# A change to a kernel

A Trainium2 kernel in raw Bass. Each change is traced through the code before it is run; then its result is given, and at the end why.

## The inputs

The reference program's inputs, by name, type and shape:

~~~text
x: float32 [8, 512, 256]
cond_256: float32 [8, 64]
L0_cond_q_right: float32 [4, 64]
L0_cond_spectral_gate: float32 [1, 1, 1, 64]
L0_ffn_W_in: float32 [256, 256]
L0_ffn_b_in: float32 [256]
L0_ffn_W_gate: float32 [256, 8]
L0_ffn_b_gate: float32 [8]
L0_ffn_W1: float32 [8, 256, 1024]
L0_ffn_b1: float32 [8, 1024]
L0_ffn_W2: float32 [8, 1024, 256]
L0_ffn_b2: float32 [8, 256]
L0_ffn_W_out: float32 [256, 256]
L0_ffn_b_out: float32 [256]
~~~

## The kernel

This version passes the check below. Parts that the changes do not touch are left out, as marked.

~~~python
import concourse.bass as bass
from concourse import mybir
from contextlib import ExitStack
def moe_program(nc, x, cond, q_right, gate, W_in, b_in, W_gate, b_gate, W1, b1, W2, b2, W_out, b_out, out):
    f32, f16, bf16, i32 = mybir.dt.float32, mybir.dt.float16, mybir.dt.bfloat16, mybir.dt.int32
    ALU, ACT, AX = mybir.AluOpType, mybir.ActivationFunctionType, mybir.AxisListType
    P = 128
    N, D = x.shape
    E, _, F = W1.shape
    KD, KF = D // P, F // P
    NT = N // P
    K = 2
    TS = 256
    H = TS // P
    NTILE = (K * N + E * (TS - 1)) // TS
    NA = NTILE * H
    CH = D // 4
    NCOND = cond.shape[0]
    XG = 4
    NG = NT // XG
    NP = NT // 2
# ... lines 22 to 28 stand in the diff
        def sb(name, shape, dt):
            return ctx.enter_context(nc.sbuf_tensor(name, shape, dt))
        def sem(name):
            return ctx.enter_context(nc.semaphore(name))
        bank = [ctx.enter_context(nc.psum_tensor(f"bank{i}", [P, 512], f32)) for i in range(8)]
        FB = [bank[i] for i in (0, 1, 6, 7)]
        XB = [bank[i] for i in (2, 3)]
        YB = [bank[i] for i in (4, 5)]
        LB = [bank[i] for i in (6, 7)]
        TB = [bank[i] for i in (2, 3)]
        ZB = [bank[i] for i in (0, 1, 4, 5)]
        w1s = sb("w1s", [P, E, 2, KD, F], f16)
        w2s = sb("w2s", [P, E, 2, KF, D], f16)
        ident = sb("ident", [P, P], f32)
        ones = sb("ones", [P, P], f32)
        ones16 = sb("ones16", [P, P], f16)
        ones3 = sb("ones3", [3, P], bf16)
        before = sb("before", [P, P], f16)
# ... lines 47 to 68 left out
        bT = sb("bT", [P, E * KF + KD], f32)
# ... lines 70 to 72 left out
        def cut1(at, n, pattern, **sizes):
            return front1[:, at:at + n].rearrange(pattern, **sizes)
# ... lines 75 to 81 stand in the diff
        b3f = front1[0:3, 12544:12544 + 3 * D].rearrange("p (q d) -> p q d", q=3)
        b3r = front1[0:3, 13312:13312 + 3 * D // 2].bitcast(bf16).rearrange("p (q d) -> p q d", q=3)
        bin3 = front1[0:3, 13696:13696 + D].bitcast(bf16)
        xt_sb = cut2(0, NT * D, "p (i t k c) -> p i t k c", t=2, k=KD, c=P)
        xt_t = cut2(0, NT * D, "p (t k c) -> p t k c", k=KD, c=P)
# ... lines 87 to 94 left out
        mx = sb("mx", [P, 6, NT], f32)
        route = sb("route", [P, K, NT], f32)
        cnt = sb("cnt", [P, 8, E], f32)
        cnti = sb("cnti", [P, 2, E], i32)
        order_i = sb("order_i", [P, E], i32)
# ... lines 100 to 103 left out
        sloti = sb("sloti", [P, 3, K, NT], i32)
        slot16 = sb("slot16", [P, 2, K, NT], f16)
        ptmp = sb("ptmp", [P, NA], f32)
        dmap = sb("dmap", [P, NA], f32)
        dst = sb("dst", [P, NA], i32)
        src = sb("src", [P, 2, NA], i32)
# ... lines 110 to 126 stand in the diff
        h12 = sb("h12", [P, E, 2], f32)
        kk = sb("kk", [P, 6, E], f32)
# ... lines 129 to 143 stand in the diff
        raw2 = region[:, RR + RAW:RR + 2 * RAW].rearrange("p (k d) -> p k d", k=KF)
        ohb = region[:, 0:K * P * NT // 2].bitcast(f16).rearrange("p (k b c q) -> p k b c q", k=K, c=P, q=2)
        oha = region[:, 4096:4096 + K * NA * NT].bitcast(f16).rearrange("p (k b s c q) -> p k b s c q", k=K, s=2, c=NA,
                                                                        q=2)
        CT = 2
# ... lines 149 to 159 left out
        s_x = [sem(f"x_loaded{i}") for i in range(NG)]
# ... lines 161 to 173 left out
        s_we = sem("weff_copied")
        s_wgp = sem("gate_product")
        s_wg = sem("gate_copied")
# ... lines 177 to 179 left out
        s_zpr, s_zc, s_zsq = sem("z_product"), sem("z_copied"), sem("z_squared")
# ... lines 181 to 185 left out
        s_ord = sem("expert_order_ready")
# ... lines 187 to 193 left out
        s_zm = sem("z_norm_max_product")
        s_sq1, s_sq2 = sem("w1_squared"), sem("w2_squared")
# ... lines 196 to 206 stand in the diff
        s_yp, s_ys = sem("y_product"), sem("y_ready")
        s_sc = [sem(f"rows_scattered{i}") for i in range(2)]
# ... lines 209 to 221 left out
        z_t = zbuf.rearrange("(t p) d -> p t d", p=P)
# ... lines 223 to 229 left out
        def later(i, n):
            return not isinstance(i, int) or i >= n
        GT = NT * P * K // TS // E
# ... lines 233 to 247 left out
        def _(sp):
            for half in range(2):
                rows = slice(half * CH, (half + 1) * CH)
                with nc.allow_non_contiguous_dma(reason="a few hundred words, one per channel"):
                    sp.dma_start(qsrc[rows, 0:4], q_right.rearrange("c q -> q c")).then_inc(s_q, 16)
                    sp.dma_start(qsrc[rows, 4:4 + NCOND], cond.rearrange("c q -> q c")).then_inc(s_q, 16)
                    sp.dma_start(qsrc[rows, 4 + NCOND:5 + NCOND], gate.rearrange("c q -> q c")).then_inc(s_q, 16)
            sp.dma_start(winr[:], W_in.rearrange("(k p) n -> p k n", p=P)).then_inc(s_win, 16)
            sp.dma_start(b3f[:, 0, :], b_in.partition_broadcast(3)).then_inc(s_win, 16)
            sp.dma_start(xin[:, 0:XG], x_t[:, 0:XG, :]).then_inc(s_x[0], 16)
            sp.dma_start(wgr[:], W_gate.rearrange("(k p) n -> p k n", p=P)).then_inc(s_small, 16)
            sp.dma_start(brow[0:E * KF, :], b1.rearrange("e (c p) -> (e c) p", p=P)).then_inc(s_small, 16)
            sp.dma_start(brow[E * KF:E * KF + KD, :], b_in.rearrange("(k p) -> k p", p=P)).then_inc(s_small, 16)
            sp.dma_start(bgr[:], b_gate.rearrange("(a e) -> a e", a=1)).then_inc(s_small, 16)
            for g in range(1, NG):
# ... lines 263 to 279 stand in the diff
                sp.dma_start(xall[:, t], x_t[:, t, :]).then_inc(s_xf, 16)
            sp.wait_ge(s_sc[0], 16 * H * ((NTILE + 1) // 2))
            sp.wait_ge(s_sc[1], 16 * H * (NTILE // 2))
            def load(i, slot):
                sp.wait_ge(s_z, i - (SL - 1))
                sp.dma_start(yin[:, slot], y_t[:, bass.ds(i * CT, CT)]).then_inc(s_yi[slot], 16)
            def store(i):
                sp.wait_ge(s_o, i + 1)
                sp.dma_start(out_t[:, bass.ds(i * CT, CT), :], xall[:, bass.ds(i * CT, CT)]).then_inc(s_st, 16)
            for i in range(SL):
                sp.dma_start(yin[:, i], y_t[:, i * CT:(i + 1) * CT]).then_inc(s_yi[i], 16)
# ... lines 291 to 296 left out
            sp.wait_ge(s_st, 16 * NS)
        @block.gpsimd
        def _(pool):
            chain = [0]
            def link(ins):
                chain[0] += 1
                ins.then_inc(s_pc, 1)
                pool.wait_ge(s_pc, chain[0])
# ... lines 305 to 325 left out
            g.iota(pad_row[:], [[P, NA]], base=K * N + 1, channel_multiplier=1,
                   allow_small_or_imprecise_dtypes=True)
# ... lines 328 to 335 stand in the diff
                pool.wait_ge(s_s, j + 1)
                hx = hf[:, 0:1]
                u, low, k2, k3, k4, k5 = (kk[:, i, j:j + 1] for i in range(6))
                link(g.tensor_copy(h12[:, j, :], hw[:, j, :]))
# ... lines 340 to 346 stand in the diff
                link(g.tensor_scalar(cbits[:, :, 1, j:j + 1], cbits[:, :, 0, j:j + 1], float(1 << 23), None,
                                     ALU.mult))
                g.tensor_tensor(b1p[:, j, :], bT[:, 0:E * KF].rearrange("p (e c) -> p e c", e=E)[
                    :, bass.ds(e, 1), :].rearrange("p e c -> p (e c)"),
                    cbits[:, 2, 1, j:j + 1].bitcast(f32).to_broadcast([P, KF]), ALU.mult).then_inc(s_tab, 1)
            def gather(a):
                for h in range(H):
                    at = src[:, 1, a * H + h:a * H + h + 1]
                    g.indirect_dma_start(out=gx[:, a % 2, h, :], out_offset=None, in_=zbuf,
                                         in_offset=bass.IndirectOffsetOnAxis(ap=at, axis=0)).then_inc(s_g[a % 2], 16)
# ... lines 357 to 366 left out
            gather(1)
            pool.wait_ge(s_ho, 1)
# ... lines 369 to 375 stand in the diff
                if a:
                    scatter(a - 1)
            scatter(NTILE - 1)
            def add_bias(i, slot, j):
                t = bass.ds(i * CT, CT)
                g.tensor_tensor(xall[:, t], xall[:, t], boutb[:].unsqueeze(1).to_broadcast([P, CT, D]),
                                ALU.add).then_inc(s_xb, 1)
# ... lines 383 to 386 left out
        def _(act):
# ... lines 388 to 397 left out
                s.activation(ex[:, t], dl[:, t], ACT.Exp).then_inc(s_exp, 1)
            def z_out(i):
# ... lines 400 to 411 stand in the diff
                             ACT.Square, accum_out=wss[:, 0:1]).then_inc(s_sq1, 1)
            def w2_squares(j):
                act.wait_ge(s_w2, 32 * (j + 1))
                s.activation(w2s[:, j, 0].rearrange("p k f -> p (k f)"), raw2.rearrange("p k f -> p (k f)"),
                             ACT.Square, accum_out=wss[:, 1:2]).then_inc(s_sq2, 1)
            def piece(j, i):
                act.wait_ge(s_s, j + 1)
                raw, high, _, scale = quarter(j, i)
                s.activation(high, raw, ACT.Copy, scale=scale).then_inc(s_wh, 1)
            def copy_logits(g):
                act.wait_ge(s_lgp, g + 1)
                s.activation(lgt[:, g], LB[g][:], ACT.Copy).then_inc(s_lgc, 1)
            for i in range(NP // 2):
                copy_xt(i)
# ... lines 426 to 433 stand in the diff
                z_out(i)
                z_squares(i - 1)
# ... lines 436 to 439 left out
                if i >= 12:
                    piece(0, i - 12)
# ... lines 442 to 451 stand in the diff
                    act.wait_ge(s_tab, j + 1)
                for b in range(4):
                    act.wait_ge(s_mp, a * 4 + (b + 1))
                    if a:
                        act.wait_ge(s_mq, a * 4 + (b - 3))
                    for c in range(2):
                        f = 2 * b + c
                        m = s.activation(midf[:, b, c * TS:(c + 1) * TS], FB[b][:, c * TS:(c + 1) * TS], ACT.Relu,
# ... lines 460 to 467 stand in the diff
                        w2_squares(j + 1)
# ... lines 469 to 476 stand in the diff
                act.wait_ge(s_zp, i + 1)
                if later(i, 2):
                    act.wait_ge(s_op, i - 1)
                s.activation(zt[:, par].rearrange("p t k c -> p (t k c)"), bank[par][:], ACT.Copy).then_inc(s_zt, 1)
            def scale_first(i, slot, j):
# ... lines 482 to 484 left out
                for t in range(CT):
                    m = s.activation(y1r[:, slot % 2, t, :], yin[:, slot, t, 0, :], ACT.Copy,
                                     scale=route[:, 0, bass.ds(i * CT + t, 1)])
# ... lines 488 to 493 left out
        def _(dve):
            v = nc.vector
            chain = [0]
            def link(ins):
                chain[0] += 1
                ins.then_inc(s_dc, 1)
                dve.wait_ge(s_dc, chain[0])
# ... lines 501 to 506 left out
            v.tensor_scalar(nrm[:, 0, :], nrm[:, 2, :], 1e-8, None, ALU.add).then_inc(s_n2, 1)
            LQ = [[0, -1, -2, -3], [1, 0, -3, 2], [2, 3, 0, -1], [3, -2, 1, 0]]
            RQ = [[0, 1, 2, 3], [-1, 0, -3, 2], [-2, 3, 0, -1], [-3, -2, 1, 0]]
            for table, first, signs in ((lq, 4, LQ), (rq, 0, RQ)):
                for i in range(4):
                    for j in range(4):
                        q = signs[i][j]
                        last = v.tensor_scalar(table[:, i, j:j + 1], qsrc[:, first + abs(q):first + abs(q) + 1],
                                               -1.0 if q < 0 else 1.0, None, ALU.mult)
            last.then_inc(s_lr, 1)
# ... lines 517 to 533 left out
            for half in range(2):
                rows = slice(half * CH, (half + 1) * CH)
                for k in range(KD):
                    last = v.tensor_tensor(rt[rows, k, :].rearrange("p (i c) -> p i c", i=4),
                                           bc(mask[rows, :].unsqueeze(1), [CH, 4, CH]),
                                           bc(coef[rows, 2 * k + half, :].unsqueeze(2), [CH, 4, CH]), ALU.mult)
            last.then_inc(s_rt, 1)
            dve.wait_ge(s_btp, 1)
            v.tensor_copy(bT[:], bank[7][:, 0:E * KF + KD]).then_inc(s_bt, 1)
            dve.wait_ge(s_bt, 1)
            v.tensor_copy(binrep[:], bc(bT[:, E * KF:E * KF + KD].unsqueeze(2), [P, KD, P])).then_inc(s_rep, 1)
# ... lines 545 to 553 left out
            v.tensor_copy(bin3[:, D:2 * D], bin3[:, 0:D]).then_inc(s_b3, 1)
            def powers(j, at):
                dve.wait_ge(s_sp, j + 1)
                link(v.tensor_copy(wn[:, j], at))
                link(v.tensor_scalar(hw[:, j], wn[:, j].bitcast(i32), 24, None, ALU.logical_shift_right))
                link(v.tensor_scalar(hk[:, j], hw[:, j], -1.0, 204.0, ALU.mult, ALU.add))
                v.tensor_scalar(s12[:, j], hk[:, j], 23, None, ALU.logical_shift_left).then_inc(s_s, 1)
                dve.wait_ge(s_s, j + 1)
            def piece(j, i):
                raw, high, low, scale = quarter(j, i)
# ... lines 564 to 580 stand in the diff
                t = slice(g * LT, (g + 1) * LT)
                ie = bc(iota_e[:].unsqueeze(1), T3)
                def wide(i):
                    return bc(mx[:, i, t].unsqueeze(2), T3)
                dve.wait_ge(s_lgt, g + 1)
                link(v.tensor_tensor(lg[:, t].rearrange("p (q b) e -> p q b e", q=LQ4),
                                     LB[g][:].rearrange("p (b q e) -> p q b e", b=LT // LQ4, q=LQ4)[:, :, :, 0:E],
                                     bc(bg[:].unsqueeze(1).unsqueeze(1), [P, LQ4, LT // LQ4, E]), ALU.add))
                link(v.tensor_reduce(mx[:, 0, t], lg[:, t], AX.X, ALU.max))
                v.tensor_tensor(dl[:, t], lg[:, t], wide(0), ALU.subtract).then_inc(s_ml, 1)
                dve.wait_ge(s_ml, g + 1)
# ... lines 592 to 597 stand in the diff
                link(v.tensor_tensor(t3[:, t], pr[:, t], wide(2), ALU.is_equal))
                link(v.tensor_tensor(t3[:, t], t3[:, t], ie, ALU.mult))
                link(v.tensor_reduce(mx[:, 1, t], t3[:, t], AX.X, ALU.min))
# ... lines 601 to 609 stand in the diff
            link(v.tensor_tensor_scan(incl[:].rearrange("p e t -> p (e t)"), scan_keep[:].rearrange("p e t -> p (e t)"),
                                      TB[0][:, E * NT:2 * E * NT], 0.0, ALU.mult, ALU.add))
            link(v.scalar_tensor_tensor(cnt[:, 0, :], incl[:, :, NT - 1], float(E), iota_e[:], ALU.mult, ALU.subtract))
            link(v.tensor_tensor(pre[:], bc(cnt[:, 0, :].unsqueeze(1), E8), bc(cnt[:, 0, :].unsqueeze(2), E8),
                                 ALU.is_gt))
            link(v.tensor_reduce(cnt[:, 1, :], pre[:], AX.X, ALU.add))
            link(v.tensor_tensor(pick[:], bc(iota_row[:, 0:E].unsqueeze(2), E8), bc(cnt[:, 1, :].unsqueeze(1), E8),
                                 ALU.is_equal))
# ... lines 618 to 623 stand in the diff
            link(v.tensor_copy(cnt[:, 3, :], cnti[:, 1, :]))
            link(v.tensor_tensor(etmp[:], pre[:], bc(cnt[:, 3, :].unsqueeze(1), E8), ALU.mult))
            link(v.tensor_reduce(cnt[:, 4, :], etmp[:], AX.X, ALU.add))
            link(v.tensor_scalar(cnt[:, 5, :], cnt[:, 4, :], float(TS), None, ALU.mult))
            link(v.tensor_tensor(sv[:], sv[:], bc(cnt[:, 5, :].unsqueeze(2), [P, E, NT]), ALU.add))
            link(v.tensor_tensor(ohs[:], oh[:], bc(sv[:].rearrange("p e t -> p t e").unsqueeze(1), [P, K, NT, E]),
                                 ALU.mult))
            link(v.tensor_reduce(slot[:], ohs[:], AX.X, ALU.add))
            link(v.tensor_copy(sloti[:, 0], slot[:]))
# ... lines 633 to 638 stand in the diff
                c = slot16[:, 0, k, :].rearrange("p (b q) -> p b q", q=2)
# ... lines 640 to 648 stand in the diff
            link(v.tensor_tensor(te[:, 0], bc(iota_row[0:1, 0:NTILE].unsqueeze(2), [1, NTILE, E]),
                                 bc(cnt[0:1, 6, :].unsqueeze(1), [1, NTILE, E]), ALU.is_ge))
            link(v.tensor_reduce(te[:, 1, :, 0], te[:, 0], AX.X, ALU.add))
            v.tensor_scalar(tile_e[:], te[:, 1, :, 0], float(E - 1), None, ALU.min).then_inc(s_te, 1)
            link(v.tensor_tensor(etmp[:], pick[:], bc(hf[:, 1:1 + E].unsqueeze(1), E8), ALU.mult))
# ... lines 654 to 660 stand in the diff
            link(v.scalar_tensor_tensor(ptmp[:], dmap[:], 0.0, pad_row[:], ALU.is_equal, ALU.mult))
            link(v.scalar_tensor_tensor(dst[:], dmap[:], -1.0, ptmp[:], ALU.add, ALU.add))
# ... lines 663 to 668 stand in the diff
            v.tensor_reduce(zmax[:, 0:1], zss[:], AX.X, ALU.max).then_inc(s_zn, 1)
            piece(0, 3)
            dve.wait_ge(s_zt1, 1)
            v.tensor_reduce(ztop[:], LB[0][0:1, 0:P], AX.X, ALU.max).then_inc(s_zt2, 1)
# ... lines 673 to 687 stand in the diff
                if a >= 2:
                    dve.wait_ge(s_sc[par], a // 2 * (16 * H))
                for h in range(H):
                    last = v.scalar_tensor_tensor(ysb[:, par, h, :], YB[par][:, h * D:(h + 1) * D],
# ... lines 692 to 694 left out
                last.then_inc(s_ys, 1)
            def tile(a, par, j):
                for b in range(4):
                    dve.wait_ge(s_mf, a * 4 + (b + 1))
                    v.tensor_copy(mids[:, par, 0, b, :], midf[:, b, :]).then_inc(s_mh, 1)
                    dve.wait_ge(s_mh, a * 4 + (b + 1))
# ... lines 701 to 717 stand in the diff
            y_out(NTILE - 1, 0)
            def finish(i, par):
# ... lines 720 to 722 left out
                v.tensor_tensor(xall[:, t], bank[2 + par][:].rearrange("p (t d) -> p t d", t=CT), xall[:, t],
                                ALU.add).then_inc(s_o, 1)
            def mix(i, slot, j):
# ... lines 726 to 729 left out
                for t in range(CT):
                    last = v.scalar_tensor_tensor(ztok[:, slot % 2, t, :], yin[:, slot, t, 1, :],
                                                  route[:, 1, bass.ds(i * CT + t, 1)], y1r[:, slot % 2, t, :],
                                                  ALU.mult, ALU.add)
                last.then_inc(s_z, 1)
# ... lines 735 to 740 left out
        def _(pe):
            mm, tr = nc.tensor.matmul, nc.tensor.transpose
# ... lines 743 to 745 left out
            tr(bank[7][:, 0:NR], brow[:], ident[0:NR, 0:NR]).then_inc(s_btp, 1)
            def x_pair(i):
                g = 2 * i // XG
                pe.wait_ge(s_x[g], 16)
                if i >= 2:
                    pe.wait_ge(s_xt, i - 1)
                for t in range(2):
                    for k in range(KD):
                        last = tr(TB[i % 2][:, (t * KD + k) * P:(t * KD + k + 1) * P],
                                  xin[:, 2 * i + t, k * P:(k + 1) * P], ident[:])
                last.then_inc(s_xtp, 1)
            def logits_half(g):
                pe.wait_ge(s_xt, (g + 1) * NP // 2)
                for k in range(KD):
                    for q in range(LQ4):
                        t = g * LT + q * (LT // LQ4)
                        last = mm(LB[g][q * (P // LQ4):(q + 1) * (P // LQ4), :], wg[:, k, :],
                                  xt_t[:, t:t + LT // LQ4, k, :], start=(k == 0), stop=(k == KD - 1))
                last.then_inc(s_lgp, 1)
            def logits_t(g):
                pe.wait_ge(s_lgc, g + 1)
                for b in range(LT // LQ4):
                    last = tr(LB[g][:, b * P:(b + 1) * P], lgt[:, g, b * P:(b + 1) * P], ident[:])
# ... lines 769 to 775 stand in the diff
                        last = mm(ZB[i % 4][:, t * D:(t + 1) * D], xt_sb[:, i, t, k, :], weff[:, k, :],
                                  start=False, stop=(k == KD - 1), skip_group_check=True)
                last.then_inc(s_zpr, 1)
            def rows_of_slots(k):
                pe.wait_ge(s_ohu, k + 1)
                pe.wait_ge(s_oh, k + 1)
                for t in range(NT):
                    last = mm(bank[7][:, 0:2 * NA], ohb[:, k, t // 2, :, t % 2], oha[:, k, t // 2, :, :, t % 2],
                              start=(k == 0 and t == 0), stop=(k == K - 1 and t == NT - 1))
                last.then_inc(s_ohp, 1)
# ... lines 786 to 789 left out
            for ki in range(KD):
                for kj in range(KD):
                    mm(bank[1][:, ki * D:(ki + 1) * D], rt[:, kj, ki * P:(ki + 1) * P], winr[:, kj, :],
                       start=(kj == 0), stop=(kj == KD - 1))
            for kd in range(KD):
                for kj in range(KD):
                    last = mm(bank[6][:, kd * D:(kd + 1) * D], winr[:, kj, kd * P:(kd + 1) * P], rt[:, kj, :],
                              start=(kj == 0), stop=(kj == KD - 1))
# ... lines 798 to 805 stand in the diff
                    mm(bank[7][:, 128 + ki * E:128 + (ki + 1) * E], wefft[:, kd, ki * P:(ki + 1) * P], wgr[:, kd, :],
                       start=(kd == 0), stop=(kd == KD - 1))
            pe.wait_ge(s_rep, 1)
            for kd in range(KD):
                mm(bank[7][:, 192:192 + E], binrep[:, kd, :], wgr[:, kd, :], start=(kd == 0), stop=False)
            mm(bank[7][:, 192:192 + E], ones[0:1, :], bgr[:], start=False, stop=True).then_inc(s_wgp, 1)
            for i in range(6, 8):
                x_pair(i)
            def norms(j, at):
                pe.wait_ge(s_sq1, j + 1)
                pe.wait_ge(s_sq2, j + 1)
                mm(at, ones[:], wss[:], start=True, stop=True).then_inc(s_sp, 1)
            pe.wait_ge(s_wg, 1)
# ... lines 819 to 821 left out
                x_pair(i)
# ... lines 823 to 829 stand in the diff
                z_pair(i)
                if i == 2:
                    pe.wait_ge(s_m, LG)
# ... lines 833 to 863 stand in the diff
                    for c in range(2):
                        o = FB[b][:, c * TS:(c + 1) * TS]
                        for k in range(KD):
                            w = w1_at(e, 0, k, 2 * b + c)
                            mm(o, w, xs[:, par, 0, k, :], start=(k == 0), stop=False)
                            mm(o, w, xs[:, par, 1, k, :], start=False, stop=False)
                            last = mm(o, w1_at(e, 1, k, 2 * b + c), xs[:, par, 0, k, :], start=False,
# ... lines 871 to 877 stand in the diff
                for b in range(4):
                    pe.wait_ge(s_mq, a * 4 + (b + 1))
                    for c in range(2):
                        f = 2 * b + c
                        for l, w in ((0, 0), (1, 0), (0, 1)):
                            for h in range(H):
                                last = mm(YB[par][:, h * D:(h + 1) * D],
                                          mids[:, par, l, b, c * TS + h * P:c * TS + (h + 1) * P], w2_at(e, w, f),
                                          start=(f == 0 and l == 0 and w == 0 and h == 0),
                                          stop=(f == KF - 1 and w == 1), skip_group_check=True)
                last.then_inc(s_yp, 1)
            def expert(a):
                return pe.value_load(tile_e[0:1, bass.ds(a, 1)], min_val=0, max_val=E - 1)
            def tile(a, par, g, t):
# ... lines 892 to 907 stand in the diff
                pe.wait_ge(s_zt, i + 1)
                if later(i, 2):
                    pe.wait_ge(s_o, i - 1)
                for t in range(CT):
                    for k in range(KD):
                        last = mm(bank[2 + par][:, t * D:(t + 1) * D], zt[:, par, t, k, :], wout[:, k, :],
                                  start=(k == 0), stop=(k == KD - 1))
                last.then_inc(s_op, 1)
            def mix_t(i, slot, j):
# ... lines 917 to 919 left out
                for t in range(CT):
                    for k in range(KD):
                        last = tr(bank[slot % 2][:, (t * KD + k) * P:(t * KD + k + 1) * P],
                                  ztok[:, slot % 2, t, k * P:(k + 1) * P], ident[:])
                last.then_inc(s_zp, 1)
# ... lines 925 to 950 left out
~~~

## The check

Each version is built for the chip and then run in the instruction-level simulator with its race detector on. The run must end, and the outputs must be finite and agree with the reference within bounds. A version can fail by a data race, a semaphore race, a deadlock, NaN or inf, wrong values, a read of memory that it has not written, or a refusal by the build. The simulator fills memory that was never written with NaN and refuses most reads of bytes that still belong to an earlier tile.

## Change 1, to the kernel above

~~~diff
--- before.py
+++ after.py
@@ -22,7 +22,7 @@
     LG = 2
     LQ4 = 4
     LT = NT // LG
-    zbuf = nc.dram_tensor("z_by_token", (N, D), f32, kind="Internal").ap()
+    zbuf = nc.dram_tensor("z_by_token", (N, 2 * D), f16, kind="Internal").ap()
     ybuf = nc.dram_tensor("y_by_choice", (K * N + NTILE * TS, D), f32, kind="Internal").ap()
     ctx = ExitStack()
     with ctx:
@@ -75,7 +75,8 @@
         def cut2(at, n, pattern, **sizes):
             return front2[:, at:at + n].rearrange(pattern, **sizes)
         xin = cut1(0, NT * D, "p (t d) -> p t d", t=NT)
-        zst = cut1(8192, 4 * 2 * D, "p (s c) -> p s c", s=4)
+        zst = cut1(8192, 4 * 2 * D, "p (s c) -> p s c", s=4).bitcast(f16).rearrange(
+            "p s (t l d) -> p s t l d", t=2, l=2)
         rt, weff, wefft = (cut1(10240 + i * KD * D, KD * D, "p (k d) -> p k d", k=KD) for i in range(3))
         binrep = cut1(11776, KD * P, "p (k d) -> p k d", k=KD)
         winr = cut1(12032, KD * D, "p (k d) -> p k d", k=KD)
@@ -110,17 +111,23 @@
         tile_e = sb("tile_e", [1, NTILE], i32)
         te = front2[0:1, 8192:8192 + 2 * NTILE * E].rearrange("p (s a e) -> p s a e", s=2, a=NTILE)
         zss = sb("zss", [P, NT // 2], f32)
+        xmax = sb("xmax", [P, NG + 2], f32)
+        xtop = sb("xtop", [1, 1], f32)
+        zbd = sb("zbd", [P, 4], f32)
         zmax = sb("zmax", [P, 2], f32)
         ztop = sb("ztop", [1, 1], f32)
         wss = sb("wss", [P, 2], f32)
-        bss = sb("bss", [P, E], f32)
+        bss = sb("bss", [P, E + 2], f32)
+        binsq = sb("binsq", [P, KD], f32)
         sq = sb("sq", [P, E, 2], f32)
         hw = sb("hw", [P, E, 2], i32)
         hk = sb("hk", [P, E, 2], i32)
         s12 = sb("s12", [P, E, 2], i32)
         wn = sb("wn", [P, E, 2], f32)
-        sqo = sb("sqo", [P, 1 + E], f32)
+        sqo = sb("sqo", [P, 3 + E], f32)
         ho = sb("ho", [P, 1 + E], i32)
+        hz = sb("hz", [P, 1], i32)
+        hzf = sb("hzf", [P, 4], f32)
         sx = sb("sx", [P, 2], i32)
         hf = sb("hf", [P, 1 + E], f32)
         hbr = sb("hbr", [P, 3, E], f32)
@@ -129,15 +136,16 @@
         cbits = sb("cbits", [P, 3, 2, E], i32)
         b1p = sb("b1p", [P, E, KF], f32)
         b1sq = sb("b1sq", [P, E, KF], f32)
-        zj = sb("zj", [P, 2 * D], f16)
+        zj = sb("zj", [P, 2 * D], bf16)
         RAW = KD * F
         region = sb("region", [P, (3 * KF + 2 * KD) * TS + 4 * H * D + 2 * RAW], f32)
         midf = region[:, 0:KF * TS].rearrange("p (b c) -> p b c", b=4)
         xs = region[:, KF * TS:(KF + 2 * KD) * TS].bitcast(f16).rearrange("p (s l k t) -> p s l k t", s=2, l=2, k=KD)
+        xsr = region[:, KF * TS:(KF + 2 * KD) * TS].bitcast(f16).rearrange("p (s m t) -> p s m t", s=2, m=2 * KD)
         mids = region[:, (KF + 2 * KD) * TS:(3 * KF + 2 * KD) * TS].bitcast(f16).rearrange(
             "p (s l b c) -> p s l b c", s=2, l=2, b=4)
         RG = (3 * KF + 2 * KD) * TS
-        gx = region[:, RG:RG + 2 * H * D].rearrange("p (s h d) -> p s h d", s=2, h=H)
+        gx = region[:, RG:RG + 2 * H * D].bitcast(f16).rearrange("p (s h d) -> p s h d", s=2, h=H)
         ysb = region[:, RG + 2 * H * D:RG + 4 * H * D].rearrange("p (s h d) -> p s h d", s=2, h=H)
         RR = RG + 4 * H * D
         raw1 = region[:, RR:RR + RAW].rearrange("p (k f) -> p k f", k=KD)
@@ -196,11 +204,15 @@
         s_sp, s_s = sem("norms_summed"), sem("powers_ready")
         s_wh, s_wl = sem("weights_high"), sem("weights_low")
         s_bsq = sem("b1_squared")
+        s_xmx, s_xm1 = sem("x_max_ready"), sem("x_max_transposed")
+        s_xm2, s_xm3 = sem("x_top_ready"), sem("x_top_spread")
+        s_wsq = sem("weff_squared")
+        s_sx = sem("z_scale_ready")
+        s_zlo = sem("z_split")
         s_ho = sem("exponents_ready")
         s_tab = sem("tables_ready")
         s_g = [sem(f"rows_gathered{i}") for i in range(2)]
-        s_tp = sem("rows_transposed")
-        s_xh, s_xl = sem("rows_high"), sem("rows_low")
+        s_xd = [sem(f"rows_turned{i}") for i in range(2)]
         s_mp = sem("mid_product")
         s_mf = sem("mid_relu")
         s_mh, s_mq = sem("mid_high"), sem("mid_split")
@@ -263,17 +275,40 @@
                 sp.dma_start(xin[:, g * XG:(g + 1) * XG], x_t[:, g * XG:(g + 1) * XG, :]).then_inc(s_x[g], 16)
             sp.dma_start(wout[:], W_out.rearrange("(k p) n -> p k n", p=P)).then_inc(s_late, 16)
             sp.dma_start(boutb[:], b_out.partition_broadcast(P)).then_inc(s_late, 16)
-            sp.wait_ge(s_ord, 1)
-            for j in range(E):
+            def load_w1(j):
                 e = sp.value_load(order_i[0:1, j:j + 1], min_val=0, max_val=E - 1)
                 if j:
                     sp.wait_ge(s_wl, 4 * j - 2)
                 sp.dma_start(raw1[:], W1[bass.ds(e, 1)].rearrange("e (k p) f -> p (e k) f", p=P)).then_inc(s_w1, 16)
+            def load_w2(j):
+                e = sp.value_load(order_i[0:1, j:j + 1], min_val=0, max_val=E - 1)
                 if j:
                     sp.wait_ge(s_wl, 4 * j)
                 sp.dma_start(raw2[:], W2[bass.ds(e, 1)].rearrange("e (k p) f -> p (e k) f", p=P)).then_inc(s_w2, 16)
                 sp.dma_start(b2b[:, j, :], b2[bass.ds(e, 1), :].rearrange("e d -> (e d)").partition_broadcast(P)
                              ).then_inc(s_w2, 16)
+            def turn(a):
+                sp.wait_ge(s_g[a % 2], 16 * H * (a // 2 + 1))
+                if a >= 2:
+                    sp.wait_ge(s_mp, 4 * (a - 1))
+                for h in range(H):
+                    sp.dma_start(xsr[:, a % 2, :, h * P:(h + 1) * P], gx[:, a % 2, h, :], transpose=True
+                                 ).then_inc(s_xd[a % 2], 16)
+            sp.wait_ge(s_ord, 1)
+            load_w1(0)
+            load_w2(0)
+            turn(0)
+            turn(1)
+            load_w1(1)
+            load_w2(1)
+            for a in range(NTILE):
+                if a + 2 < NTILE:
+                    turn(a + 2)
+                j = a // GT + 2
+                if a % GT == 1 and j < E:
+                    load_w1(j)
+                if a % GT == 2 and j < E:
+                    load_w2(j)
             sp.wait_ge(s_mp, 4 * NTILE)
             for c in range(4):
                 t = slice(c * NT // 4, (c + 1) * NT // 4)
@@ -328,8 +363,8 @@
             link(g.memset(scan_keep[:], 1.0))
             g.memset(scan_keep[:, :, 0:1], 0.0).then_inc(s_const, 1)
             for i in range(NP):
-                pool.wait_ge(s_zc, i + 1)
-                pool.dma_start(z_t[:, 2 * i:2 * i + 2, :], zst[:, i % 4].rearrange("p (t d) -> p t d", t=2)
+                pool.wait_ge(s_zlo, i + 1)
+                pool.dma_start(z_t[:, 2 * i:2 * i + 2, :], zst[:, i % 4].rearrange("p t l d -> p t (l d)")
                                ).then_inc(s_zst[i % 4], 16)
             def table(j):
                 e = pool.value_load(order_i[0:1, j:j + 1], min_val=0, max_val=E - 1)
@@ -340,7 +375,7 @@
                 link(g.tensor_scalar(u, h12[:, j, 0:1], hx, None, ALU.add))
                 link(g.tensor_scalar(low, u, hbr[:, 1, j:j + 1], 0.0, ALU.subtract, ALU.max))
                 link(g.tensor_scalar(k2, low, hbr[:, 2, j:j + 1], -1.0, ALU.subtract, ALU.mult))
-                link(g.tensor_scalar(k3, u, k2, 127.0 - 154.0, ALU.add, ALU.add))
+                link(g.tensor_scalar(k3, h12[:, j, 0:1], k2, hzf[:, 1:2], ALU.add, ALU.add))
                 link(g.tensor_scalar(k4, h12[:, j, 1:2], k2, 127.0 - 77.0, ALU.subtract, ALU.add))
                 link(g.tensor_scalar(k5, k2, 127.0, None, ALU.add))
                 link(g.tensor_scalar(cbits[:, :, 0, j:j + 1], kk[:, 3:6, j:j + 1], 1.0, 254.0, ALU.max, ALU.min))
@@ -369,7 +404,7 @@
             table(0)
             for a in range(NTILE):
                 if a + 2 < NTILE:
-                    pool.wait_ge(s_tp, a + 1)
+                    pool.wait_ge(s_xd[a % 2], 16 * H * (a // 2 + 1))
                     gather(a + 2)
                 if a % GT == 2 and a // GT + 1 < E:
                     table(a // GT + 1)
@@ -400,12 +435,14 @@
                 act.wait_ge(s_zpr, i + 1)
                 if i >= 4:
                     act.wait_ge(s_zst[i % 4], 16 * (i // 4))
-                s.activation(zst[:, i % 4], ZB[i % 4][:], ACT.Copy).then_inc(s_zc, 1)
+                s.activation(zst[:, i % 4, :, 0, :], ZB[i % 4][:].rearrange("p (t d) -> p t d", t=2), ACT.Copy,
+                             scale=sx[:, 0:1].bitcast(f32)).then_inc(s_zc, 1)
             def z_squares(i):
                 act.wait_ge(s_zc, i + 1)
                 if i:
                     act.wait_ge(s_zsq, i)
-                s.activation(zj[:], zst[:, i % 4], ACT.Square, accum_out=zss[:, i:i + 1]).then_inc(s_zsq, 1)
+                s.activation(zj[:].rearrange("p (t d) -> p t d", t=2), zst[:, i % 4, :, 0, :], ACT.Square,
+                             accum_out=zss[:, i:i + 1]).then_inc(s_zsq, 1)
             def w1_squares(j):
                 act.wait_ge(s_w1, 16 * (j + 1))
                 s.activation(w1s[:, j, 0].rearrange("p k f -> p (k f)"), raw1.rearrange("p k f -> p (k f)"),
@@ -426,8 +463,14 @@
             copy_logits(0)
             for i in range(NP // 2, NP):
                 copy_xt(i)
+                if i == 9:
+                    act.wait_ge(s_we, 1)
+                    s.activation(zj[:], weff.rearrange("p k d -> p (k d)"), ACT.Square,
+                                 accum_out=bss[:, E + 1:E + 2]).then_inc(s_wsq, 1)
             exp(0)
             copy_logits(1)
+            act.wait_ge(s_sx, 1)
+            act.wait_ge(s_wsq, 1)
             z_out(0)
             exp(1)
             for i in range(1, NP):
@@ -442,10 +485,6 @@
             z_squares(NP - 1)
             act.wait_ge(s_te, 1)
             act.wait_ge(s_ho, 1)
-            def rows_high(a, par):
-                act.wait_ge(s_tp, a + 1)
-                s.activation(xs[:, par, 0].rearrange("p k t -> p (k t)"), XB[par][:], ACT.Copy,
-                             scale=sx[:, 0:1].bitcast(f32)).then_inc(s_xh, 1)
             def tile(a, par, j):
                 r = act.value_load(tile_e[0:1, a:a + 1], min_val=0, max_val=E - 1)
                 if a % GT == 0 and j < E:
@@ -460,8 +499,6 @@
                                          bias=b1p[:, bass.ds(r, 1), f:f + 1].rearrange("p e c -> p (e c)"),
                                          scale=cbits[:, 0, 1, bass.ds(r, 1)].bitcast(f32))
                     m.then_inc(s_mf, 1)
-                if 0 < a < NTILE - 1:
-                    rows_high(a + 1, 1 - par)
                 if j + 1 < E:
                     if a % GT == 0:
                         w1_squares(j + 1)
@@ -469,8 +506,6 @@
                     if 0 < a % GT < 3:
                         for i in range(2):
                             piece(j + 1, 2 * (a % GT - 1) + i)
-            rows_high(0, 0)
-            rows_high(1, 1)
             for a in range(NTILE):
                 tile(a, a % 2, a // GT)
             def copy_mix(i, par):
@@ -564,17 +599,50 @@
                 dve.wait_ge(s_wh, 4 * j + i + 1)
                 v.scalar_tensor_tensor(low, raw, scale, high, ALU.mult, ALU.subtract).then_inc(s_wl, 1)
             link(v.tensor_tensor(b1sq[:].rearrange("p e c -> p (e c)"), bT[:, 0:E * KF], bT[:, 0:E * KF], ALU.mult))
-            v.tensor_reduce(bss[:], b1sq[:], AX.X, ALU.add).then_inc(s_bsq, 1)
+            link(v.tensor_tensor(binsq[:], bT[:, E * KF:E * KF + KD], bT[:, E * KF:E * KF + KD], ALU.mult))
+            v.tensor_reduce(bss[:, E:E + 1], binsq[:], AX.X, ALU.add)
+            v.tensor_reduce(bss[:, 0:E], b1sq[:], AX.X, ALU.add).then_inc(s_bsq, 1)
+            def x_max(g):
+                dve.wait_ge(s_x[g], 16)
+                v.tensor_reduce(xmax[:, g:g + 1], xin[:, g * XG:(g + 1) * XG].rearrange("p t d -> p (t d)"), AX.X,
+                                ALU.max, apply_absolute_value=True).then_inc(s_xmx, 1)
+            for g in range(3):
+                x_max(g)
             dve.wait_ge(s_wep, 1)
             v.tensor_copy(weff.rearrange("p k d -> p (k d)"), bank[1][:])
             v.tensor_copy(wefft.rearrange("p k d -> p (k d)"), bank[6][:]).then_inc(s_we, 1)
             dve.wait_ge(s_wgp, 1)
             v.tensor_copy(wg[:, :, 0:E], bank[7][:, 128:128 + KD * E].rearrange("p (k e) -> p k e", k=KD))
-            v.tensor_copy(sqo[:, 1:1 + E], bank[7][:, 256:256 + E])
             v.tensor_copy(bg[:], bank[7][:, 192:192 + E]).then_inc(s_wg, 1)
-            dve.wait_ge(s_wg, 1)
-            link(v.tensor_scalar(ho[:, 1:1 + E], sqo[:, 1:1 + E].bitcast(i32), 24, None, ALU.logical_shift_right))
-            link(v.tensor_copy(hf[:, 1:1 + E], ho[:, 1:1 + E]))
+            for g in range(3, NG):
+                x_max(g)
+            dve.wait_ge(s_xmx, NG)
+            link(v.tensor_reduce(xmax[:, NG:NG + 1], xmax[:, 0:NG], AX.X, ALU.max))
+            v.tensor_tensor(xmax[:, NG + 1:NG + 2], xmax[:, NG:NG + 1], xmax[:, NG:NG + 1], ALU.mult).then_inc(s_xmx, 1)
+            dve.wait_ge(s_xm1, 1)
+            v.tensor_reduce(xtop[:], bank[5][0:1, 0:P], AX.X, ALU.max).then_inc(s_xm2, 1)
+            def z_scale():
+                dve.wait_ge(s_xm3, 1)
+                v.tensor_copy(sqo[:, 1:3 + E], bank[5][:, 256:256 + E + 2])
+                link(v.tensor_scalar(zbd[:, 0:1], bank[5][:, 192:193], 2.0 * D, None, ALU.mult))
+                link(v.tensor_tensor(zbd[:, 1:2], zbd[:, 0:1], sqo[:, 2 + E:3 + E], ALU.mult))
+                link(v.scalar_tensor_tensor(zbd[:, 2:3], sqo[:, 1 + E:2 + E], 2.0, zbd[:, 1:2], ALU.mult, ALU.add))
+                link(v.tensor_scalar(hz[:], zbd[:, 2:3].bitcast(i32), 24, None, ALU.logical_shift_right))
+                v.tensor_scalar(ho[:, 1:1 + E], sqo[:, 1:1 + E].bitcast(i32), 24, None, ALU.logical_shift_right)
+                link(v.tensor_scalar(sx[:, 1:2], hz[:], -1.0, 204.0, ALU.mult, ALU.add))
+                v.tensor_scalar(sx[:, 0:1], sx[:, 1:2], 23, None, ALU.logical_shift_left).then_inc(s_sx, 1)
+                dve.wait_ge(s_sx, 1)
+                v.tensor_copy(hf[:, 1:1 + E], ho[:, 1:1 + E])
+                link(v.tensor_copy(hzf[:, 0:1], hz[:]))
+                link(v.tensor_scalar(hzf[:, 1:2], hzf[:, 0:1], 127.0 - 154.0, None, ALU.add))
+                link(v.tensor_scalar(hzf[:, 2:3], hzf[:, 0:1], -77.0, None, ALU.add))
+            def z_low(i):
+                dve.wait_ge(s_zc, i + 1)
+                for t in range(2):
+                    last = v.scalar_tensor_tensor(zst[:, i % 4, t, 1, :], ZB[i % 4][:, t * D:(t + 1) * D],
+                                                  sx[:, 0:1].bitcast(f32), zst[:, i % 4, t, 0, :], ALU.mult,
+                                                  ALU.subtract)
+                last.then_inc(s_zlo, 1)
             T3 = [P, LT, E]
             dve.wait_ge(s_wg, 1)
             for g in range(LG):
@@ -592,6 +660,8 @@
                 link(v.scalar_tensor_tensor(t3[:, t], dl[:, t], 0.0, ie, ALU.is_equal, ALU.mult))
                 link(v.tensor_reduce(mx[:, 1, t], t3[:, t], AX.X, ALU.min))
                 link(v.tensor_tensor(oh[:, 0, t], ie, wide(1), ALU.is_equal))
+                if g == 0:
+                    z_scale()
                 dve.wait_ge(s_exp, g + 1)
                 link(v.scalar_tensor_tensor(pr[:, t], oh[:, 0, t], -2.0, ex[:, t], ALU.mult, ALU.add))
                 link(v.tensor_reduce(mx[:, 2, t], pr[:, t], AX.X, ALU.max))
@@ -601,9 +671,8 @@
                 link(v.tensor_tensor(oh[:, 1, t], ie, wide(1), ALU.is_equal))
                 v.tensor_tensor(m16[:, :, t].rearrange("p e t -> p t e"), oh[:, 0, t], oh[:, 1, t], ALU.add
                                 ).then_inc(s_m, 1)
-            link(v.tensor_scalar(mx[:, 3, :], mx[:, 2, :], 1.0, None, ALU.add))
-            link(v.reciprocal(route[:, 0, :], mx[:, 3, :]))
-            v.tensor_tensor(route[:, 1, :], route[:, 0, :], mx[:, 2, :], ALU.mult)
+            for i in range(2):
+                z_low(i)
             E8 = [P, E, E]
             dve.wait_ge(s_rank, 1)
             rk = TB[0][:].rearrange("p (s e t) -> p s e t", s=2, e=E)
@@ -618,6 +687,7 @@
             link(v.tensor_tensor(etmp[:], pick[:], bc(iota_row[:, 0:E].unsqueeze(1), E8), ALU.mult))
             link(v.tensor_reduce(cnt[:, 2, :], etmp[:], AX.X, ALU.add))
             v.tensor_copy(order_i[:], cnt[:, 2, :]).then_inc(s_ord, 1)
+            z_low(2)
             v.tensor_tensor(sv[:], incl[:], rk[:, 0], ALU.add)
             link(v.tensor_scalar(cnti[:, 0, :], incl[:, :, NT - 1], float(TS - 1), None, ALU.add))
             link(v.tensor_scalar(cnti[:, 1, :], cnti[:, 0, :], TS.bit_length() - 1, None, ALU.logical_shift_right))
@@ -633,6 +703,8 @@
             link(v.tensor_scalar(sloti[:, 1], sloti[:, 0], P.bit_length() - 1, None, ALU.logical_shift_right))
             link(v.tensor_scalar(sloti[:, 2], sloti[:, 0], P - 1, None, ALU.bitwise_and))
             link(v.tensor_copy(slot16[:], sloti[:, 1:3]))
+            for i in range(3, 6):
+                z_low(i)
             NB = NT // 2
             for k in range(K):
                 u = slot16[:, 1, k, :].rearrange("p (b q) -> p b q", q=2)
@@ -640,9 +712,12 @@
                 tt = t16[:].rearrange("p (b q) -> p b q", q=2)
                 v.tensor_tensor(ohb[:, k], bc(iota16[:].unsqueeze(1), [P, NB, P, 2]),
                                 bc(u.unsqueeze(2), [P, NB, P, 2]), ALU.is_equal).then_inc(s_ohu, 1)
+                z_low(6 + 3 * k)
                 link(v.tensor_tensor(ohc[:], bc(iota16[:, 0:NA].unsqueeze(1), [P, NB, NA, 2]),
                                      bc(c.unsqueeze(2), [P, NB, NA, 2]), ALU.is_equal))
+                z_low(7 + 3 * k)
                 v.tensor_tensor(oha[:, k, :, 0], ohc[:], bc(tt.unsqueeze(2), [P, NB, NA, 2]), ALU.mult)
+                z_low(8 + 3 * k)
                 v.tensor_scalar(oha[:, k, :, 1], ohc[:], pid[:, k:k + 1], None, ALU.mult).then_inc(s_oh, 1)
                 dve.wait_ge(s_oh, k + 1)
             link(v.tensor_tensor(cnt[:, 6, :], cnt[:, 4, :], cnt[:, 3, :], ALU.add))
@@ -654,7 +729,9 @@
             link(v.tensor_reduce(hbr[:, 0, :], etmp[:], AX.X, ALU.add))
             v.tensor_scalar(hbr[:, 1, :], hbr[:, 0, :], 62.0, None, ALU.add)
             link(v.tensor_scalar(hbr[:, 2, :], hbr[:, 0, :], -1.0, 76.0, ALU.mult, ALU.add))
+            z_low(12)
             powers(0, TB[1][:, 0:2])
+            z_low(13)
             dve.wait_ge(s_ohp, K)
             link(v.tensor_copy(ptmp[:], bank[7][:, NA:2 * NA]))
             link(v.scalar_tensor_tensor(dmap[:], bank[7][:, 0:NA], float(K * P), ptmp[:], ALU.mult, ALU.add))
@@ -663,6 +740,8 @@
             link(v.tensor_scalar(src[:, 0, :], dmap[:], -1.0, 0.0, ALU.add, ALU.max))
             v.tensor_scalar(src[:, 1, :], src[:, 0, :], K.bit_length() - 1, None,
                             ALU.logical_shift_right).then_inc(s_idx, 1)
+            z_low(14)
+            z_low(15)
             for i in range(3):
                 piece(0, i)
             dve.wait_ge(s_zsq, NP)
@@ -673,15 +752,11 @@
             dve.wait_ge(s_zm, 1)
             link(v.tensor_copy(zmax[:, 1:2], LB[0][:, 0:1]))
             link(v.tensor_scalar(ho[:, 0:1], zmax[:, 1:2].bitcast(i32), 24, None, ALU.logical_shift_right))
-            v.tensor_copy(hf[:, 0:1], ho[:, 0:1])
-            link(v.tensor_scalar(sx[:, 1:2], ho[:, 0:1], -1.0, 204.0, ALU.mult, ALU.add))
-            v.tensor_scalar(sx[:, 0:1], sx[:, 1:2], 23, None, ALU.logical_shift_left).then_inc(s_ho, 1)
-            dve.wait_ge(s_ho, 1)
-            def rows_low(a, par):
-                dve.wait_ge(s_xh, a + 1)
-                v.scalar_tensor_tensor(xs[:, par, 1].rearrange("p k t -> p (k t)"), XB[par][:],
-                                       sx[:, 0:1].bitcast(f32), xs[:, par, 0].rearrange("p k t -> p (k t)"),
-                                       ALU.mult, ALU.subtract).then_inc(s_xl, 1)
+            link(v.tensor_copy(hzf[:, 3:4], ho[:, 0:1]))
+            v.tensor_tensor(hf[:, 0:1], hzf[:, 3:4], hzf[:, 2:3], ALU.add).then_inc(s_ho, 1)
+            link(v.tensor_scalar(mx[:, 3, :], mx[:, 2, :], 1.0, None, ALU.add))
+            link(v.reciprocal(route[:, 0, :], mx[:, 3, :]))
+            v.tensor_tensor(route[:, 1, :], route[:, 0, :], mx[:, 2, :], ALU.mult)
             def y_out(a, par):
                 r = dve.value_load(tile_e[0:1, a:a + 1], min_val=0, max_val=E - 1)
                 dve.wait_ge(s_yp, a + 1)
@@ -701,17 +776,13 @@
                     v.tensor_tensor(mids[:, par, 1, b, :], midf[:, b, :], mids[:, par, 0, b, :],
                                     ALU.subtract).then_inc(s_mq, 1)
                     if b == 2 and a % GT == 1 and j + 1 < E:
-                        powers(j + 1, XB[par][:, 0:2])
-                if 0 < a < NTILE - 1:
-                    rows_low(a + 1, 1 - par)
+                        powers(j + 1, XB[0][:, 0:2])
                 if 0 < a % GT < 3 and j + 1 < E:
                     for i in range(2):
                         piece(j + 1, 2 * (a % GT - 1) + i)
                 if a:
                     y_out(a - 1, 1 - par)
             dve.wait_ge(s_te, 1)
-            rows_low(0, 0)
-            rows_low(1, 1)
             dve.wait_ge(s_tab, 1)
             for a in range(NTILE):
                 tile(a, a % 2, a // GT)
@@ -769,7 +840,9 @@
                 last.then_inc(s_lgt, 1)
             def z_pair(i):
                 if i >= 4:
-                    pe.wait_ge(s_zc, i - 3)
+                    pe.wait_ge(s_zlo, i - 3)
+                if i == 3:
+                    pe.wait_ge(s_sx, 1)
                 mm(ZB[i % 4][:], ones3[:], bin3[:], start=True, stop=False, skip_group_check=True)
                 for t in range(2):
                     for k in range(KD):
@@ -798,8 +871,6 @@
             last.then_inc(s_wep, 1)
             for i in range(4, 6):
                 x_pair(i)
-            pe.wait_ge(s_bsq, 1)
-            mm(bank[7][:, 256:256 + E], ones[:], bss[:], start=True, stop=True)
             pe.wait_ge(s_we, 1)
             for ki in range(KD):
                 for kd in range(KD):
@@ -823,7 +894,14 @@
             logits_t(0)
             for i in range(12, NP):
                 x_pair(i)
+            pe.wait_ge(s_xmx, NG + 1)
+            tr(bank[5][0:1, 0:P], xmax[:, NG + 1:NG + 2], ident[:]).then_inc(s_xm1, 1)
             logits_half(1)
+            pe.wait_ge(s_bsq, 1)
+            pe.wait_ge(s_wsq, 1)
+            mm(bank[5][:, 256:256 + E + 2], ones[:], bss[:], start=True, stop=True)
+            pe.wait_ge(s_xm2, 1)
+            mm(bank[5][:, 192:193], ones[0:1, :], xtop[:], start=True, stop=True).then_inc(s_xm3, 1)
             z_pair(0)
             logits_t(1)
             for i in range(1, NP):
@@ -833,31 +911,22 @@
                     m_et = m16[:].rearrange("p e t -> p (e t)")
                     mm(TB[0][:, 0:E * NT], before[:], m_et, start=True, stop=True)
                     mm(TB[0][:, E * NT:2 * E * NT], ones16[:], m_et, start=True, stop=True).then_inc(s_rank, 1)
-                if i == 9:
+                if i == 11:
                     rows_of_slots(0)
-                if i == 10:
+                if i == 12:
                     norms(0, TB[1][:, 0:2])
-                if i == 11:
+                if i == 13:
                     rows_of_slots(1)
             pe.wait_ge(s_zn, 1)
             tr(LB[0][0:1, 0:P], zmax[:, 0:1], ident[:]).then_inc(s_zt1, 1)
             pe.wait_ge(s_zt2, 1)
             mm(LB[0][:, 0:1], ones[0:1, :], ztop[:], start=True, stop=True).then_inc(s_zm, 1)
-            def rows_t(a, par, count):
-                pe.wait_ge(s_g[par], count * (16 * H))
-                if later(a, 2):
-                    pe.wait_ge(s_xl, a - 1)
-                for k in range(KD):
-                    for h in range(H):
-                        last = tr(XB[par][:, k * TS + h * P:k * TS + (h + 1) * P], gx[:, par, h, k * P:(k + 1) * P],
-                                  ident[:])
-                last.then_inc(s_tp, 1)
             def w1_at(e, l, k, c):
                 return w1s[:, bass.ds(e, 1), l, k, c * P:(c + 1) * P].rearrange("p e f -> p (e f)")
             def w2_at(e, l, c):
                 return w2s[:, bass.ds(e, 1), l, c, :].rearrange("p e f -> p (e f)")
-            def first_layer(a, par, e, rank=None):
-                pe.wait_ge(s_xl, a + 1)
+            def first_layer(a, par, e, count, rank=None):
+                pe.wait_ge(s_xd[par], count * (16 * H))
                 for b in range(4):
                     if later(a, 1):
                         pe.wait_ge(s_mf, a * 4 + (b - 3))
@@ -871,7 +940,7 @@
                                       stop=(k == KD - 1))
                     last.then_inc(s_mp, 1)
                     if b == 1 and rank is not None:
-                        norms(rank, XB[par][:, 0:2])
+                        norms(rank, XB[0][:, 0:2])
             def second_layer(a, par, e):
                 if later(a, 2):
                     pe.wait_ge(s_ys, a - 1)
@@ -892,16 +961,13 @@
                 if t == 0 and (not isinstance(a, int) or g < E):
                     pe.wait_ge(s_wl, g * 4 + 4)
                 split = not isinstance(a, int) or g + 1 < E
-                first_layer(a, par, expert(a), g + 1 if t == 1 and split else None)
+                first_layer(a, par, expert(a), g * (GT // 2) + (t // 2 + 1), g + 1 if t == 1 and split else None)
                 if t == 2 and split:
                     pe.wait_ge(s_s, g + 2)
-                if not isinstance(a, int) or 0 < a < NTILE - 1:
-                    rows_t(a + 1, 1 - par, g * (GT // 2) + ((t + 1) // 2 + 1))
                 if later(a, 1):
                     second_layer(a - 1, 1 - par, expert(a - 1))
-            rows_t(0, 0, 1)
-            rows_t(1, 1, 1)
             pe.wait_ge(s_te, 1)
+            pe.wait_ge(s_ho, 1)
             tiles(pe, tile)
             second_layer(NTILE - 1, 0, expert(NTILE - 1))
             def project(i, par):
~~~

### Trace

1. Hunks in order.
- `zbuf` becomes (N, 2D) f16, and `zst` becomes an f16 view [slot, t, l, d].
- New `xmax`, `xtop`, `zbd`, `binsq`, `hz`, `hzf`; wider `bss` and `sqo`; `zj` is bf16; new `xsr`; `gx` is f16.
- New semaphores `s_xmx`, `s_xm1..3`, `s_wsq`, `s_sx`, `s_zlo`, `s_xd`; `s_tp`, `s_xh`, `s_xl` go.
- SP: `load_w1`, `load_w2` and `turn` (DMA transposes), interleaved.
- Pool: stores wait on `s_zlo`, k3 uses `hzf`, gathers wait on `s_xd`.
- ACT: scaled `z_out`, squares of the high half, squares of `weff`; `rows_high` goes.
- DVE: `x_max`, `z_scale`, `z_low`; `route` moves; `rows_low` goes; powers read XB[0].
- PE: bank 5 is used for the bounds, `rows_t` goes, `first_layer` waits on `s_xd`, slot products move to i = 11, 12, 13.

2. Shapes. The views imply D=256, KD=2. The z loop (zst slots, 16 `z_low` calls) gives NP=16, NT=32, N=4096. With KF=8 and E=8 (the case traced), GT=4, NTILE=(8192+2040)//256=39, NA=78. One `zst` slot is 512 words, or 1024 f16 = 2·2·256. One `gx` row is 512 f16, the 1024 bytes of the old row. `xsr` has m=l*KD+k, and source column l·256+k·128+p lands at partition p, block m. That equals `xs`. The type is 2-byte, partitions are 128, and destination starts are multiples of 32 bytes, so the Trainium skill's transpose limits hold, including SBUF destination and HWDGE issue. All transposes are issued from SP, so there is no second transposing stream.

3. Region aliases. `xs` is words 2048..3071, inside `ohb` 0..4095; `gx` is 7168..8191, inside `oha` 4096..9087. Could `turn(0)` overwrite operands still being read? It waits on `s_g`; the gather needs `s_idx`, which DVE raises after `dve.wait_ge(s_ohp, K)`. Both slot products have ended by then. `raw1` starts at 9216, beyond both.

4. Ring counts. `turn(a)` waits `16 * H * (a // 2 + 1)` on `s_g` and `4 * (a - 1)` on `s_mp`. For a=2: 64 and 4, so tile 0 has finished reading slot 0. For a=21: 352 and 80, after tile 19. For a=38: 640 and 148, after tile 36. PE's count is 2g+t//2+1: a=0 gives 1, a=21 gives 11, a=38 gives 20, matching. Can increments of tile a+2 fill a wait for tile a? `gather(a+2)` waits for the full `s_xd` of `turn(a)`, and `turn(a+2)` also waits for tile a's products. No mixing.

5. SP order. `load_w1(1)` waits `s_wl` 2 and `load_w2(1)` waits 4, both met by pieces of expert 0. At a=1, `turn(3)` needs `s_mp` 8, then `load_w1(2)` needs `s_wl` 6, which DVE gives in tile 1. At a=2, `turn(4)` needs 12 and `load_w2(2)` needs 8 after tile 2. At a=5, `load_w1(3)` needs 10. Tile 8 is the first to square expert 3. Each load precedes its use without a ring.

6. z loop progress. `z_pair(4)` needs `s_zlo` 1; `z_low(0)` follows both `s_m` increments, and PE waits for them after `z_pair(2)`. DVE's `z_low(8)` needs `z_pair(8)`, which needs `s_zlo` 5. `s_oh` 1 comes after `z_low(8)`; PE waits for it only after `z_pair(11)`, which needs `s_zlo` 8. `z_low(11)` needs that pair only. `z_low(12)` needs `z_pair(12)`, after slot product 0. Powers then need norms after pair 12. ACT's `piece(0, 0)` at i=12 follows `z_out(12)`, so DVE can reach powers. The lines placing the first weight squares are left out. Pairs 14 and 15 need `s_zlo` 11 and 12. This chain closes.

7. Early chain. PE's `tr` waits `s_xmx` 9; DVE gives eight plus one from x alone. `s_xm2` leads to `s_xm3`, and `z_scale` comes after `s_ml` 1. ACT's `s_wsq` comes after `copy_xt(9)` and needs only `s_we`. `exp(0)` is released by `s_ml` before DVE waits for `s_xm3`. ACT waits for `s_sx` before `z_out(0)`, while `exp(1)` follows it. `z_pair(0)` and `logits_t(1)` need nothing later.

8. Bank 5. `tr(bank[5][0:1, 0:P]...)` raises `s_xm1`; DVE reads those columns and raises `s_xm2`. PE meanwhile runs `logits_half(1)` and then writes `bank[5][:, 256:256 + E + 2]` before `pe.wait_ge(s_xm2, 1)`. Is that read ordered with that write? Neither `s_bsq` nor `s_wsq` orders it. The bytes are disjoint, but bank and quadrant are shared, which the Trainium skill's PSUM page calls a collision if they overlap in time. Eight 512-column matmuls of `logits_half(1)` stand between, while DVE is already waiting for `s_xm1` to make a 128-element read. Actual overlap is improbable, though not excluded. The 192 write waits for `s_xm2`; `start=True` clears bits, not data. `z_pair(3)` waits for `s_sx`, after DVE's last bank 5 read.

9. Other banks. `z_pair(i)` waits `s_zlo` i−3, so both readers of `ZB[i % 4]` have finished. PE's added `s_ho` wait covers `z_low(12..15)` and DVE's read of `LB[0]`, which is FB[2]. Norms in XB[0] at a=1 and a=5 are separated by PE's `s_s` wait at t=2.

10. Arithmetic. `sqo[1+E]` is the bias sum and `sqo[2+E]` the weff sum. `zbd` is 2·D·xmax²·|W|²+2·|b|², an upper bound for a row of z. The scale 2^(77−hz) keeps the high half below about 2^14.5, inside f16. Squares near 2^29 fit the bf16 scratch `zj`. Does a loose bound ruin precision? If z sits near 2^3 after scaling, high plus low still resolve to about 2^−24 absolute. The later exponent is ho+hz−77, exactly `hf`; k3 is h12+k2+hz−27, the old value with hz in place of the old exponent.

11. Hazards of small operands. `zj` is rewritten only after ACT waits `s_wsq`. `sx` is read after `s_sx` on both engines. `sqo` is read after a linked instruction. `hzf` reaches Pool through `s_ho`. `z_low` has one PSUM input and writes f16 into SBUF. `bss` has two writers, and PE waits for both `s_bsq` and `s_wsq`. `route` is first needed in the final mixing, far beyond later DVE increments.

12. Weighing. Waits, ring counts and scales close. The sole blemish is the unordered bank 5 pair of step 8: disjoint bytes, kept apart by several matmuls. If the detector orders by bank rather than by overlap, it would be reported first, as a data race. The riskiest new access otherwise is the transpose into `xs`, closed by `sp.wait_ge(s_mp, 4 * (a - 1))`. The forecast is a pass, with the bank pair as the main doubt.

Verdict before the run: it passes the check (chance of passing: 60 in 100).

### Result

The version failed with a data race.

~~~text
PsumBankConflict: PSUM bank conflict (core 0): PE WRITE(bank5) and the earlier DVE READ(bank5) both use PSUM bank 5, partitions 0-31, and nothing orders them: the earlier instruction is DVE instruction #85 and engine PE is only synchronized with DVE instructions through #84.
Prior Instruction I-5169 : DVE TensorReduce wait:S[x_max_transposed]>=1 out=[dt.float32@xtop_set:[[1, 1], [1, 1]]] in=[dt.float32@bank5_set:[[512, 1], [1, 128]]] op=AluOpType.max axis=AxisListType.X  update:S[x_top_ready]++1
Current Instruction I-7446 :  PE Matmult wait:S[weff_squared]>=1 out=[dt.float32@bank5_set+256:[[512, 128], [1, 10]]] in=[dt.float32@bss_set:[[10, 128], [1, 10]], dt.float32@ones_set:[[128, 128], [1, 128]]] start_tensor_calc=True stop_tensor_calc=True tile_size=(128, 128) tile_position=(0, 0) 
~~~

## Trying a fix

Step 8 found it: DVE #85 reads `bank5` into `xtop`, and the PE write at `bank5+256`, which waits on `weff_squared`, knows DVE only through #84. The existing `s_xm2` wait has to come before that write; disjoint columns do not order a shared bank.

~~~diff
--- before.py
+++ after.py
@@ -900,6 +900,6 @@
             pe.wait_ge(s_bsq, 1)
             pe.wait_ge(s_wsq, 1)
+            pe.wait_ge(s_xm2, 1)
             mm(bank[5][:, 256:256 + E + 2], ones[:], bss[:], start=True, stop=True)
-            pe.wait_ge(s_xm2, 1)
             mm(bank[5][:, 192:193], ones[0:1, :], xtop[:], start=True, stop=True).then_inc(s_xm3, 1)
             z_pair(0)
~~~

With `s_xm2` awaited first, both later bank 5 products follow the `xtop` read, and `z_pair(3)` still waits for `s_sx`. No deadlock arises: that read needs only `s_xm1`, which PE raised before `logits_half(1)`. Count and space totals stay the same. The run stopped early, so the transposes, the `s_xd` counts and the final values remain untested; they close on paper and are the main remaining risk. Chance of passing: 77 in 100.

The patched version passed the check.

The run confirms that the patched version is built, runs to its end and passes, so the transposes and `s_xd` counts left open in the forecast hold in the simulator; it was not run on a chip. The patch cures the fault by moving one existing wait. It gives up only the chance for the `bss` product to run beside the `xtop` read.

## Why change 1 failed

The rule is in the check's message and on the Trainium skill's PSUM page: two engines must be kept apart by bank and quadrant, not by address. Before the change the `bss` product went to bank 7 after `pe.wait_ge(s_bsq, 1)`. DVE's earlier copy of `bT` out of that bank precedes `s_bsq`, so that wait ordered the pair. In bank 5 the same `s_bsq` comes from work that DVE does before the new read, so it does not order the new pair.

On a chip the overlap raises `PSUM_COLLISION` and can spoil the read. The matmuls of `logits_half(1)` make a real overlap unlikely, but no semaphore excludes it (not run).

The trace in hindsight. Step 8 had the exact pair and the bank and quadrant rule, and stated that neither `s_bsq` nor `s_wsq` orders it. It then let the distance in the queue, "Eight 512-column matmuls of `logits_half(1)` stand between", stand in for order. Step 12 made the failure conditional on a detector that "orders by bank rather than by overlap", and forecast a pass. The check forbids conflicting accesses that nothing orders, a PSUM bank conflict among them, so the printed position of `pe.wait_ge(s_xm2, 1)` after the first matmul already decided the case.

The count in step 8 is right. `logits_half` loops over KD=2 and LQ4=4, which is eight matmuls, and each covers LT // LQ4 = 4 tiles of 128 columns, so 512 columns is right for NT=32; what fails is the inference from duration. Step 12's words "Waits, ring counts and scales close" contradict step 8, where one wait comes too late. Two details that played no part in the failure are also wrong. Step 1 lists i = 12 among the slot products, but that position holds `norms`. Step 10's "about 2^−24 absolute" is too fine: just above 2^3 the high half steps by 2^−7, so the residual reaches about 2^−8, just below which f16 steps by 2^−19, and the pair resolves only to about 2^−20.

To carry over. When a change lets two engines access one PSUM bank in the same quadrant, look for waits that order the two accesses; disjoint columns and intervening matmuls do not order them.
